# A change to a kernel

A Trainium2 kernel in raw Bass. Each change is traced through the code before it is run; then its result is given, and at the end why.

## The inputs

From the reference program:

~~~python
kernel_name = 'mk_macaron_d1_jaxref_r4_9c28f5'
_drawn_inputs = setup_inputs
def setup_inputs(seed: int=0):
    np.random.seed(seed)
    _w = jnp.asarray
    def _L0_attn_setup():
        import jax, jax.numpy as jnp
        import numpy as np
        E = 256
        HID = 256
        H = 16
        D = HID // H
        ROPE_BASE = 10000.0
        def _rope(t):
            S = t.shape[2]
            inv_freq = 1.0 / ROPE_BASE ** (jnp.arange(0, D, 2, dtype=jnp.float32) / D)
            ang = jnp.arange(S, dtype=jnp.float32)[:, None] * inv_freq[None, :]
            cos, sin = (jnp.cos(ang), jnp.sin(ang))
            t1, t2 = (t[..., 0::2], t[..., 1::2])
            r1 = t1 * cos - t2 * sin
            r2 = t1 * sin + t2 * cos
            return jnp.stack([r1, r2], axis=-1).reshape(t.shape).astype(t.dtype)
        key = jax.random.key(seed)
        ks = jax.random.split(key, 7)
        sc_in = 1.0 / np.sqrt(E)
        sc_hid = 1.0 / np.sqrt(HID)
        return {'x': jax.random.normal(ks[0], (2, 512, E), dtype=jnp.float32), 'Wq': jax.random.normal(ks[1], (HID, E), dtype=jnp.float32) * sc_in, 'Wk': jax.random.normal(ks[2], (HID, E), dtype=jnp.float32) * sc_in, 'Wv': jax.random.normal(ks[3], (HID, E), dtype=jnp.float32) * sc_in, 'bv': jax.random.normal(ks[4], (HID,), dtype=jnp.float32) * sc_in, 'Wo': jax.random.normal(ks[5], (E, HID), dtype=jnp.float32) * sc_hid, 'bo': jax.random.normal(ks[6], (E,), dtype=jnp.float32) * sc_hid}
    _L0_attn_in = _L0_attn_setup()
    def _L0_ffn_setup():
        import jax, jax.numpy as jnp
        import numpy as np
        import math
        BETA = 0.9
        THRESHOLD = 1.0
        NUM_STEPS = 5
        ALPHA = 2.0
        @jax.custom_vjp
        def spike_fn(u):
            return (u > 0).astype(u.dtype)
        def _spike_fwd(u):
            return (spike_fn(u), u)
        def _spike_bwd(u, g):
            s = jnp.pi / 2.0 * ALPHA * u
            return (g * (ALPHA / 2.0) / (1.0 + s * s),)
        spike_fn.defvjp(_spike_fwd, _spike_bwd)
        key = jax.random.key(seed)
        k1, k2, k3 = jax.random.split(key, 3)
        n_embd = 256
        x = jax.random.normal(k1, (4, 512, n_embd), dtype=jnp.float32)
        W_fc = jax.random.normal(k2, (4 * n_embd, n_embd), dtype=jnp.float32) / math.sqrt(n_embd)
        W_proj = jax.random.normal(k3, (n_embd, 4 * n_embd), dtype=jnp.float32) / math.sqrt(4 * n_embd)
        return {'x': x, 'W_fc': W_fc, 'W_proj': W_proj}
    _L0_ffn_in = _L0_ffn_setup()
    _d = {'L0_attn_x': _L0_attn_in['x'], 'L0_attn_Wq': _L0_attn_in['Wq'], 'L0_attn_Wk': _L0_attn_in['Wk'], 'L0_attn_Wv': _L0_attn_in['Wv'], 'L0_attn_bv': _L0_attn_in['bv'], 'L0_attn_Wo': _L0_attn_in['Wo'], 'L0_attn_bo': _L0_attn_in['bo'], 'L0_ffn_W_fc': _L0_ffn_in['W_fc'], 'L0_ffn_W_proj': _L0_ffn_in['W_proj']}
    _x0 = _d['L0_attn_x']
    _d['L0_attn_x'] = jax.random.normal(jax.random.fold_in(jax.random.key(seed), 1), (2, 2048, 256), dtype=_x0.dtype)
    del _x0
    return _d
def setup_inputs(seed=0):
    import zlib
    import numpy as np
    out = dict(_drawn_inputs(seed))
    spreads = {}
    factors = {}
    for name, (base, spread) in spreads.items():
        noise = np.random.default_rng([zlib.crc32(name.encode()), seed]).standard_normal(out[name].shape)
        drawn = base * np.exp(spread * noise) if base else spread * noise
        out[name] = jnp.asarray(drawn.astype(out[name].dtype))
    for name, factor in factors.items():
        out[name] = (out[name] * factor).astype(out[name].dtype)
    return out
~~~

## The kernel

This version passes the check below. Parts that the changes do not touch are left out, as marked.

~~~python
import concourse.bass as bass
from concourse import mybir
from contextlib import ExitStack
F32 = mybir.dt.float32
F32R = mybir.dt.float32r
BF16 = mybir.dt.bfloat16
ALU = mybir.AluOpType
ACT = mybir.ActivationFunctionType
AX = mybir.AxisListType
P = 128
E = 256
EC = E // P
F = 1024
FC = F // P
B = 2
S = 2048
TOK = B * S
CH = 512
T = CH // P
NC = TOK // CH
H = 16
D = 16
G = 4
NG = H // G
EPS = 1e-5
BETA = 0.9
THRESHOLD = 1.0
STEPS = 5
HB = 3
LAG = 2
QS, KS = (0, 0, 1, 1, 0, 2), (0, 1, 0, 1, 2, 0)
NT = len(QS)
KR = NT * D
KC = KR + 3
NEG = -3.0e38
def ffn_phase(nc, first, src, dst, w, io):
    tag = "a" if first else "c"
    with ExitStack() as ctx:
        def sb(name, shape, dt=F32):
            return ctx.enter_context(nc.sbuf_tensor(f"{name}_{tag}", shape, dt))
        def pb(name, shape, dt=F32):
            return ctx.enter_context(nc.psum_tensor(f"{name}_{tag}", shape, dt))
        def sem(name):
            return ctx.enter_context(nc.semaphore(f"{name}_{tag}"))
        PN = 3 * E if first else E
# ... lines 46 to 96 left out
        CONSTS = 16 * (4 if first else 2)
        SP = 3 * (STEPS - 1) + 1
        def rows(ap, c):
            return ap[bass.ds(c * CH, CH), :].rearrange("(t p) e -> p t e", p=P)
        def pipeline(eng, body):
            lo, hi, end = (3, NC - 1, NC + 2) if first else (2, NC - 1, NC + 1)
            def at(it, n):
                body(it, n + 1 < NC, n < NC, 1 <= n <= NC, first and n >= 2)
            for n in range(lo):
                at(n, n)
            with eng.Fori(lo, hi) as it:
                at(it, lo)
            for n in range(hi, end):
                at(n, n)
        block = ctx.enter_context(nc.Block())
        @block.sync
        def _(sp):
            sp.dma_start(ident[:, :], w["ident"]).then_inc(s["const_in"], 16)
            sp.dma_start(bias[:, :], w["bv" if first else "bo"].partition_broadcast(P)).then_inc(s["const_in"], 16)
            if first:
                for tab, name in ((cosb, "cos"), (sinb, "sin")):
# ... lines 118 to 126 left out
            def body(it, pre, ffn, post, tail):
                if pre:
                    if first:
                        sp.wait_ge(s["pre_norm"], it + 1)
                    else:
                        sp.wait_ge(s["xb_done"], it + 1)
                        sp.wait_ge(s["a_T"], it + 1)
                        sp.dma_start(ain[:, :, :], rows(io["attn"], it + 1)).then_inc(s["a_in"], 16)
                    sp.dma_start(xin[:, :, :], rows(src, it + 1)).then_inc(s["x_in"], 16)
                if post:
                    m = it - 1
                    sp.wait_ge(s["sum_done"], m + 1)
                    sp.dma_start(rows(dst, m), xsum[:, :, :]).then_inc(s["sum_out"], 16)
                if first and ffn:
                    sp.dma_start(xres[:, :, :], rows(src, it)).then_inc(s["res_in"], 16)
                if tail:
                    j = it - 2
                    sp.wait_ge(s["fill_evac"], 6 * j + 6)
                    for a in range(3):
                        sp.dma_start(io["qkT"][a].rearrange("(k p) n -> p k n", p=P)[:, :, bass.ds(j * CH, CH)],
                                     qkT[:, a, :, :]).then_inc(s["qkT_out"], 16)
                if first and post:
                    sp.wait_ge(s["v_evac"], it)
                    sp.dma_start(rows(io["v"], it - 1), v[:, :, :]).then_inc(s["v_out"], 16)
# ... lines 151 to 157 left out
            def std(which, c, l):
                act.wait_ge(s[which + "_var"], c + 1)
                act.activation(l[:, 1, :], l[:, 0, :], ACT.Sqrt).then_inc(s[which + "_std"], 1)
            def high(which, c, hi):
                act.wait_ge(s[which + "_T"], c + 1)
                act.activation(hi[:, :, :], tps[:, :, :], ACT.Copy).then_inc(s[which + "_hi"], 1)
            def parts_evac(j, k):
                act.wait_ge(s["fill_done"], 6 * j + k + 1)
                if k == 0:
                    act.wait_ge(s["qkT_out"], 48 * j)
                act.activation(qkT[:, k // 2, 2 * (k % 2):2 * (k % 2) + 2, :],
                               gpsb[k % 2].rearrange("p (k n) -> p k n", k=2), ACT.Copy).then_inc(s["fill_evac"], 1)
            def body(it, pre, ffn, post, tail):
                j = it - 2
                for f in range(FC):
                    if ffn:
                        n = it * FC + f
                        act.wait_ge(s["up_done"], n + 1)
                        if f >= 2 or post:
                            act.wait_ge(s["sq_done"], n - 1)
                        act.activation(relu[:, f % 2, :], ups[:, f % 2, :], ACT.Relu).then_inc(s["relu_done"], 1)
                        act.wait_ge(s["relu_done"], n + 1)
                        if f >= HB or post:
                            act.wait_ge(s["down_done"], n - HB + 1)
                        act.activation(h_hi[:, f % HB, :], relu[:, f % 2, :], ACT.Square).then_inc(s["hi_done"], 1)
                    if first and post and f == 3:
                        std("mid", it - 1, mln)
                    if first and pre and f == 4:
                        std("pre", it + 1, ln)
                    if tail and f == 4:
                        act.wait_ge(s["rope_done"], 2 * T * (j + 1))
                        act.wait_ge(s["fill_done"], 6 * j)
                        act.activation(parts[:, 0, :, :], rq[:, :, :], ACT.Copy).then_inc(s["p0_done"], 1)
                    if tail and f == 5:
                        act.wait_ge(s["rest_done"], j + 1)
                        act.activation(parts[:, 1, :, :], rest[:, :, :], ACT.Copy).then_inc(s["p1_done"], 1)
                    if first and post and f == 6:
                        act.wait_ge(s["qk_done"], T * (it - 1))
                        high("mid", it - 1, mT_hi)
                    if not first and pre and f == 3:
                        act.wait_ge(s["o_done"], it + 1)
                        act.wait_ge(s["a_T"], it + 2)
                        act.activation(mT_hi[:, :, :], tps[:, :, :], ACT.Copy).then_inc(s["a_hi"], 1)
                    if not first and pre and f == 6:
                        std("pre", it + 1, ln)
                if pre:
                    act.wait_ge(s["up_done"], FC * it + FC)
                    high("pre", it + 1, xT_hi)
                if tail:
                    parts_evac(j, 0)
                if ffn:
                    act.wait_ge(s["down_done"], FC * it + FC)
                    act.wait_ge(s["spike"], SP * it)
                    act.activation(y[:, :, :], yps[:, :, :], ACT.Copy).then_inc(s["y_evac"], 1)
                if tail:
                    for k in range(1, 6):
                        parts_evac(j, k)
                if first and post:
                    for t in range(T):
                        act.wait_ge(s["qk_done"], T * (it - 1) + t + 1)
                        if t == 0:
                            act.wait_ge(s["rope_done"], 2 * T * (it - 1))
                        act.activation(qk[:, t, :], gps[:, t % 2, :], ACT.Copy).then_inc(s["qk_evac"], 1)
# ... lines 221 to 232 left out
        def _(dve):
            def norm_stats(which, c, x, st, m, l):
                for t in range(T):
                    dve.bn_stats(st[:, t, :], x[:, t, :]).then_inc(s[which + "_stats"], 1)
                dve.wait_ge(s[which + "_stats"], T * c + T)
                dve.sem_inc(passed[1], 1)
                for t in range(T):
                    dve.bn_aggr(m[:, t, :], st[:, t, :]).then_inc(s[which + "_aggr"], 1)
                dve.wait_ge(s[which + "_aggr"], T * c + T)
                dve.tensor_scalar(l[:, 0, :], m[:, :, 1], EPS, None, ALU.add).then_inc(s[which + "_var"], 1)
# ... lines 243 to 259 left out
            def low(which, c, hi, lo):
                dve.wait_ge(s[which + "_hi"], c + 1)
                dve.tensor_tensor(lo[:, :, :], tps[:, :, :], hi[:, :, :].bitcast(F32), ALU.subtract)\
                   .then_inc(s[which + "_evac"], 1)
# ... lines 264 to 286 left out
            def sum_(c):
                dve.wait_ge(s["count_T"], c + 1)
                if first:
                    dve.wait_ge(s["res_in"], 16 * (c + 1))
                else:
                    dve.wait_ge(s["res_done"], c + 1)
                dve.wait_ge(s["sum_out"], 16 * c)
                dve.scalar_tensor_tensor(out=xsum[:, :, :].rearrange("p t e -> p (t e)"), in0=gpsb[0],
                                         scalar=0.5 / STEPS, in1=xres[:, :, :].rearrange("p t e -> p (t e)"),
                                         op0=ALU.mult, op1=ALU.add).then_inc(s["sum_done"], 1)
            def attn_sum(c):
                dve.wait_ge(s["o_done"], c + 1)
                dve.wait_ge(s["xb_done"], c + 1)
                dve.wait_ge(s["kept"], c)
                dve.tensor_tensor(x2[:, :, :].rearrange("p t e -> p (t e)"), gps[:, :, :].rearrange("p g n -> p (g n)"),
                                  xb[:, :, :].rearrange("p t e -> p (t e)"), ALU.add).then_inc(s["x2_done"], 1)
                dve.wait_ge(s["x2_done"], c + 1)
            def body(it, pre, ffn, post, tail):
                j = it - 2
                for f in range(FC):
                    if ffn:
                        n = it * FC + f
                        dve.wait_ge(s["sq_done"], n + 1)
                        dve.wait_ge(s["hi_done"], n + 1)
                        if f >= HB or post:
                            dve.wait_ge(s["down_done"], n - HB + 1)
                        dve.tensor_tensor(h_lo[:, f % HB, :], hsq[:, f % 2, :], h_hi[:, f % HB, :].bitcast(F32),
                                          ALU.subtract).then_inc(s["lo_done"], 1)
                    if first:
                        if post and f == 2:
                            sum_(it - 1)
                            dve.wait_ge(s["sum_done"], it)
                            norm_stats("mid", it - 1, xsum, mstats, mmv, mln)
                        if post and f == 3:
                            norm("mid", it - 1, xsum, xm, mmv, mln)
                        if pre and f == 4:
                            dve.wait_ge(s["x_in"], 16 * (it + 2))
                            norm_stats("pre", it + 1, xin, stats, mv, ln)
                        if pre and f == 5:
                            norm("pre", it + 1, xin, xn, mv, ln)
                        if tail and f == 4:
                            dve.wait_ge(s["p0_done"], j + 1)
                            dve.tensor_tensor(rest[:, :, :], rq[:, :, :], parts[:, 0, :, :], ALU.subtract)\
                               .then_inc(s["rest_done"], 1)
                        if tail and f == 5:
                            dve.wait_ge(s["p1_done"], j + 1)
                            dve.tensor_tensor(parts[:, 2, :, :], rest[:, :, :], parts[:, 1, :, :], ALU.subtract)\
                               .then_inc(s["p2_done"], 1)
                        if post and f == 6:
                            low("mid", it - 1, mT_hi, mT_lo)
                    else:
                        if post and f < 5:
                            spikes(it - 1, 3 * f, min(3 * f + 3, SP))
                        if pre and f == 3:
                            low("a", it + 1, mT_hi, mT_lo)
                        if pre and f == 5:
                            attn_sum(it + 1)
                            norm_stats("pre", it + 1, x2, stats, mv, ln)
                        if pre and f == 6:
                            norm("pre", it + 1, x2, xn, mv, ln)
                        if post and f == 7:
                            sum_(it - 1)
                if pre:
                    low("pre", it + 1, xT_hi, xT_lo)
                if first and ffn:
                    spikes(it, 0, SP)
                if first and post:
                    dve.wait_ge(s["v_done"], it)
                    dve.wait_ge(s["v_out"], 16 * (it - 1))
                    dve.tensor_tensor(v[:, :, :], tps[:, :, :].rearrange("p c (t e) -> p (c t) e", e=E),
                                      bias[:, :].unsqueeze(1).broadcast_to([P, T, E]), ALU.add)\
                       .then_inc(s["v_evac"], 1)
            for i, (st, hi, lo) in enumerate(split):
                dve.wait_ge(s["w_hi"], i + 1)
                dve.tensor_tensor(lo, st, hi.bitcast(F32), ALU.subtract).then_inc(s["w_lo"], 1)
            if first:
                dve.wait_ge(s["x_in"], 16)
                norm_stats("pre", 0, xin, stats, mv, ln)
                norm("pre", 0, xin, xn, mv, ln)
            else:
                low("a", 0, mT_hi, mT_lo)
                attn_sum(0)
# ... lines 369 to 373 left out
        def _(pool):
            def rope(j, t):
# ... lines 376 to 378 left out
                def table(tab):
                    return tab[:, bass.ds(T * j + t, 1), :, :].rearrange("p o k i -> p (o k) i").unsqueeze(2)\
                        .broadcast_to([P, 2, H, D // 2])
                for n, (half, tab) in enumerate(((0, cosb), (1, sinb), (0, sinb), (1, cosb))):
                    pool.tensor_tensor(prod[:, n, :].rearrange("p (k h i) -> p k h i", k=2, h=H), x[:, :, :, :, half],
                                       table(tab), ALU.mult).then_inc(s["rope_mul"], 1)
# ... lines 385 to 387 left out
                p4 = prod[:, :, :].rearrange("p n (h i) -> p n h i", i=D // 2)
                pool.tensor_tensor(o[:, :, :, 0], p4[:, 0], p4[:, 1], ALU.subtract).then_inc(s["rope_done"], 1)
                pool.tensor_tensor(o[:, :, :, 1], p4[:, 2], p4[:, 3], ALU.add).then_inc(s["rope_done"], 1)
                pool.wait_ge(s["rope_done"], 2 * (T * j + t + 1))
            def add_bias(c):
                pool.wait_ge(s["x_in"], 16 * (c + 1))
                pool.wait_ge(s["x2_done"], c)
                pool.tensor_tensor(xb[:, :, :], xin[:, :, :], bias[:, :].unsqueeze(1).broadcast_to([P, T, E]), ALU.add)\
                    .then_inc(s["xb_done"], 1)
            def keep(it, ffn, post):
                if post:
                    pool.wait_ge(s["kept"], it)
                    pool.wait_ge(s["sum_done"], it - 1)
                    pool.sem_inc(passed[0], 1)
                    pool.tensor_copy(xres[:, :, :], xmid[:, :, :]).then_inc(s["res_done"], 1)
                    pool.wait_ge(s["res_done"], it)
                if ffn:
                    pool.wait_ge(s["x2_done"], it + 1)
                    pool.sem_inc(passed[0], 1)
                    pool.tensor_copy(xmid[:, :, :], x2[:, :, :]).then_inc(s["kept"], 1)
            def body(it, pre, ffn, post, tail):
                for f in range(FC):
                    if ffn:
                        n = it * FC + f
                        pool.wait_ge(s["relu_done"], n + 1)
                        if f >= 2 or post:
                            pool.wait_ge(s["lo_done"], n - 1)
                        pool.tensor_tensor(hsq[:, f % 2, :], relu[:, f % 2, :], relu[:, f % 2, :], ALU.mult)\
                            .then_inc(s["sq_done"], 1)
                    if tail and f < T:
                        rope(it - 2, f)
                    if not first and f == 0:
                        keep(it, ffn, post)
                    if not first and pre and f == 1:
                        add_bias(it + 1)
            pool.wait_ge(s["const_in"], CONSTS)
            if first:
                pool.wait_ge(s["w_lo"], 3)
            else:
                add_bias(0)
            pipeline(pool, body)
        @block.tensor
        def _(pe):
            def up(it, f, post):
                n = it * FC + f
                if f == 0:
                    pe.wait_ge(s["pre_evac"], it + 1)
                if f >= 2 or post:
                    pe.wait_ge(s["relu_done"], n - 1)
                for i, (wt, x, c) in enumerate([(a, b, c) for c in range(EC) for a, b in
                                                ((up_hi, xT_hi), (up_hi, xT_lo), (up_lo, xT_hi))]):
                    last = pe.matmul(ups[:, f % 2, :], wt[:, c, f * P:(f + 1) * P], x[:, c, :],
                                     start=(i == 0), stop=(i == 3 * EC - 1))
                last.then_inc(s["up_done"], 1)
            def down(it, f):
                if f == 0:
                    pe.wait_ge(s["y_evac"], it)
                pe.wait_ge(s["lo_done"], it * FC + f + 1)
                for c in range(EC):
                    for i, (wt, h) in enumerate(((down_hi, h_hi), (down_hi, h_lo), (down_lo, h_hi))):
                        last = pe.matmul(yps[:, c, :], wt[:, f, c * P:(c + 1) * P], h[:, f % HB, :],
                                         start=(f == 0 and i == 0), stop=(f == FC - 1 and i == 2))
                last.then_inc(s["down_done"], 1)
            def turn(x, done):
                for t in range(T):
                    for c in range(EC):
                        last = pe.transpose(tps[:, c, t * P:(t + 1) * P], x[:, t, c * P:(c + 1) * P], ident[:, :])
                last.then_inc(s[done], 1)
            def count_turn(c, pre):
                pe.wait_ge(s["spike"], SP * (c + 1))
                pe.wait_ge(s["sum_done"], c)
                if first:
                    pe.wait_ge(s["qk_evac"], T * c)
                elif pre:
                    pe.wait_ge(s["x2_done"], c + 3)
                for t in range(T):
                    for k in range(EC):
                        last = pe.transpose(gpsb[0][:, t * E + k * P:t * E + (k + 1) * P],
                                            count[:, k, t * P:(t + 1) * P], identb[:, :])
                last.then_inc(s["count_T"], 1)
# ... lines 468 to 480 left out
            def project(out, t, c0, c1):
                for i, (wt, x, c) in enumerate([(a, b, c) for c in range(EC) for a, b in
                                                ((proj_hi, mT_hi), (proj_hi, mT_lo), (proj_lo, mT_hi))]):
                    last = pe.matmul(out, x[:, c, t * P:(t + 1) * P], wt[:, c, c0:c1],
                                     start=(i == 0), stop=(i == 3 * EC - 1))
                return last
            def attn_turn(c):
                pe.wait_ge(s["a_in"], 16 * (c + 1))
                pe.wait_ge(s["pre_evac"], c)
                turn(ain, "a_T")
            def attn_out(c, post):
                pe.wait_ge(s["a_evac"], c + 1)
                if post:
                    pe.wait_ge(s["sum_done"], c - 2)
                for t in range(T):
                    last = project(gps[:, t // 2, (t % 2) * E:(t % 2 + 1) * E], t, 0, E)
                last.then_inc(s["o_done"], 1)
            def body(it, pre, ffn, post, tail):
                j, m = it - 2, it - 1
                for f in range(FC):
                    if ffn:
                        up(it, f, post)
                    if first and post and f == 2:
                        count_turn(m, pre)
                    if first and post and f == 5:
                        pe.wait_ge(s["mid_norm"], it)
                        pe.wait_ge(s["v_evac"], m)
                        if ffn:
                            pe.wait_ge(s["pre_evac"], it + 1)
                        turn(xm, "mid_T")
                    if not first and pre and f == 2:
                        attn_turn(it + 1)
                    if not first and pre and f == 4:
                        attn_out(it + 1, post)
                    if not first and post and f == 6:
                        count_turn(m, pre)
                    if ffn and f >= LAG:
                        down(it, f - LAG)
                if pre:
                    pe.wait_ge(s["pre_norm"], it + 2)
                    if first:
                        pe.wait_ge(s["mid_evac"], it)
                    else:
                        pe.wait_ge(s["a_evac"], it + 2)
                    turn(xn, "pre_T")
                if ffn:
                    down(it, FC - 2)
                if tail:
                    fill(j, 0, post)
                if ffn:
                    down(it, FC - 1)
                if tail:
                    fill(j, 1)
                if first and post:
                    pe.wait_ge(s["mid_evac"], it)
                    if pre:
                        pe.wait_ge(s["pre_evac"], it + 2)
                    for t in range(T):
                        last = project(tps[:, t // 2, (t % 2) * E:(t % 2 + 1) * E], t, 2 * E, 3 * E)
                        if tail and t % 2 == 1:
                            fill(j, 2 + t // 2)
                    last.then_inc(s["v_done"], 1)
                    if tail:
                        fill(j, 4)
                        fill(j, 5)
                    for t in range(T):
                        if t < 2:
                            if tail:
                                pe.wait_ge(s["fill_evac"], 6 * j + 5 + t)
                        else:
                            pe.wait_ge(s["qk_evac"], T * m + t - 1)
                        if t == 0:
                            pe.wait_ge(s["sum_done"], it)
                        project(gps[:, t % 2, :], t, 0, 2 * E).then_inc(s["qk_done"], 1)
                elif tail:
                    for k in range(2, 6):
                        fill(j, k)
            pe.wait_ge(s["const_in"], CONSTS)
            pe.wait_ge(s["identb_ok"], 1)
            pe.wait_ge(s["w_lo"], 3)
            if not first:
                attn_turn(0)
                attn_out(0, False)
            pe.wait_ge(s["pre_norm"], 1)
            turn(xn, "pre_T")
            pipeline(pe, body)
def attention_phase(nc, w, io):
    with ExitStack() as ctx:
        def sb(name, shape, dt=F32):
            return ctx.enter_context(nc.sbuf_tensor(name, shape, dt))
        def pb(name, shape, dt=F32):
            return ctx.enter_context(nc.psum_tensor(name, shape, dt))
        def sem(name):
            return ctx.enter_context(nc.semaphore(name))
        KB = S // P
        NJ = S // CH
        PAIRS = B * NG // 2
        PBUF = 4
        VW = 32
        qT = [sb(f"qT{p}", [P, NJ, G, CH], BF16) for p in range(2)]
        kT = [sb(f"kT{p}", [P, G, S], BF16) for p in range(2)]
        v_in = [sb(f"v_in{p}", [P, KB, G * D]) for p in range(2)]
        v_w = [sb(f"v_w{p}", [P, KB, G, VW]) for p in range(2)]
        probs = sb("probs", [P, PBUF, G, CH])
        ident, identb = sb("ident_b", [P, P]), sb("identb_b", [P, P], BF16)
        mask, maskb = sb("mask_b", [P, P]), sb("maskb", [P, P], BF16)
        maxes = sb("maxes", [P, G, T, NJ])
        negmax, negrest = sb("negmax", [P, G * T]), sb("negrest", [P, G * T])
        negparts = sb("negparts", [P, P // (G * T), G * T], BF16)
        shiftT = sb("shiftT", [3 * G * T, P], BF16)
        osum = sb("osum", [P, CH])
        denom = sb("denom", [P, T * G])
        att = sb("att", [P, T, G * D])
        s_ps = [pb(f"s_ps{p}", [P, 2, CH]) for p in range(2)]
        m_ps = pb("m_ps", [P, 2, CH])
        o_ps = pb("o_ps", [P, CH])
        t_ps = pb("t_ps", [P, CH])
        const_in, const_ok, ones_ok = sem("const_in_b"), sem("const_ok_b"), sem("ones_ok")
        qk_in = [sem(f"qk_in{p}") for p in range(2)]
        vs_in = [sem(f"vs_in{p}") for p in range(2)]
        v_ready, s_done, exp_done, diag_done, pv_done = (sem(n) for n in (
            "v_ready", "s_done", "exp_done", "diag_done", "pv_done"))
        max_done, max_read, neg_done, neg_step, neg_turned, neg_out, shift_in = (sem(n) for n in (
            "max_done", "max_read", "neg_done", "neg_step", "neg_turned", "neg_out", "shift_in"))
        neg_zero = sem("neg_zero")
        passed = sem("passed_b")
        o_read, o_turned, denom_done, att_done, att_out = (sem(n) for n in (
            "o_read", "o_turned", "denom_done", "att_done", "att_out"))
        def step_no(n, j):
            return NJ * n + j
        def exp_units(n, j, i):
            return 80 * n + 4 * j * (j + 1) + 2 * i
        def key_blocks(n, j, i):
            return 40 * n + 2 * j * (j + 1) + i
        SLOTS = NJ * (NJ + 1) * T // 2
        UNITS = [(j, t, h, k, CH if k < j else P * (t + 1))
                 for j in range(NJ) for t in range(T) for h in range(G) for k in range(j + 1)]
        MAX_FROM, MAX_TO = -18, 21
        def place_units():
            cost = [u[4] + 110 for u in UNITS]
            room = []
            for s in range(MAX_FROM, MAX_TO):
                j, b = [(j, b) for j in range(NJ) for b in range(T * j + T)][s % SLOTS]
                room.append(1 + T - max(0, b - T * j))
            slots, done, full, u = {}, 0, 0, 0
            for s, r in zip(range(MAX_FROM, MAX_TO), room):
                full += r * sum(cost) / sum(room)
                slots[s] = []
                while u < len(UNITS) and (done + cost[u] / 2 <= full):
                    slots[s].append(u)
                    done += cost[u]
                    u += 1
            assert u == len(UNITS)
            return slots
        unit_slots = place_units()
        found = [max(s for s in unit_slots for u in unit_slots[s] if UNITS[u][0] == m) for m in range(NJ)]
        TURN, OUT = 1, 2
        turn_slots = {f + TURN: m for m, f in enumerate(found)}
        out_slots = {f + OUT: m for m, f in enumerate(found)}
        SUM = 3
        sum_slots = [2 * j * (j + 1) + SUM for j in range(NJ)]
        def due(slots, s):
            return [(ahead, slots[x]) for ahead, x in ((0, s), (1, s - SLOTS)) if x in slots]
        def turns_before_sum(j):
            return sum(x <= sum_slots[j] for x in turn_slots) + sum(SLOTS + x <= sum_slots[j] for x in turn_slots)
        def sums_before_turn(m):
            x = found[m] + TURN
            return sum(y < x for y in sum_slots) - sum(y >= x + SLOTS for y in sum_slots) - 1
        LOADS = 16 * NT * (NJ + 1)
        FREE_P, FREE_S, FREE_M = PBUF, 2, 2
        def wait(eng, sem, value):
            if not isinstance(value, int) or value > 0:
                eng.wait_ge(sem, value)
        def preceding(dn, j):
            return (dn, j - 1) if j else (dn - 1, NJ - 1)
        def exists(i, dn):
            return not isinstance(i, int) or 2 * i + dn < B * NG
        def steps(eng, body):
            turn = [(dn, j) for dn in range(2) for j in range(NJ)][2:] + [(2, 0), (2, 1)]
            body(0, 0, 0, False)
            body(0, 0, 1, False)
            with eng.Fori(0, PAIRS - 1) as i:
                for dn, j in turn:
                    body(i, dn, j, False)
            for dn, j in turn[:-2]:
                body(PAIRS - 1, dn, j, (dn, j) == (1, NJ - 1))
        def place(i, dn):
            i, dn = i + dn // 2, dn % 2
            return (i // 2) * S, ((i % 2) * 2 + dn) * (G * D)
        block = ctx.enter_context(nc.Block())
        @block.sync
        def _(sp):
            sp.dma_start(ident[:, :], w["ident"]).then_inc(const_in, 16)
            sp.dma_start(mask[:, :], w["mask"]).then_inc(const_in, 16)
            def load(i, dn, terms):
                tok, row = place(i, dn)
                p = dn % 2
                for m in terms:
                    q, k = (io["qkT"][a, bass.ds(row + first, G * D), bass.ds(tok, S)] for a, first in
                            ((QS[m], 0), (KS[m], E)))
                    for j in range(NJ):
                        sp.dma_start(qT[p][D * m:D * (m + 1), j, :, :],
                                     q[:, j * CH:(j + 1) * CH].rearrange("(h d) t -> d h t", d=D))\
# ... lines 684 to 689 left out
            def shift(i, dn, j):
                n = 2 * i + dn
                sp.wait_ge(neg_out, step_no(n, j) + 1)
                for a in range(3):
                    sp.dma_start(qT[dn % 2][KR + a:KR + a + 1, j, :, :],
                                 shiftT[a * G * T:(a + 1) * G * T, :]).then_inc(shift_in, 16)
            def body(i, dn, j, final):
                n = 2 * i + dn
                if j < 3 and exists(i, dn + 1):
                    if j == 0 and (dn > 0):
                        sp.wait_ge(s_done, exp_units(n, 0, 0))
                        sp.wait_ge(v_ready, n)
                    load(i, dn + 1, (2 * j, 2 * j + 1))
                for b in range(T * j + T):
                    if b == SUM and (dn, j) != (0, 0):
                        store(i, *preceding(dn, j))
                    for ahead, m in due(out_slots, key_blocks(0, j, b)):
                        if exists(i, dn + ahead):
                            shift(i, dn + ahead, m)
                if final:
                    store(i, dn, j)
            def store(i, dn, j):
                tok, row = place(i, dn)
                sp.wait_ge(att_done, step_no(2 * i + dn, j) + 1)
                sp.dma_start(io["attn"][bass.ds(tok + j * CH, CH), bass.ds(row, G * D)]
                             .rearrange("(t p) n -> p t n", p=P), att[:, :, :]).then_inc(att_out, 16)
            load(0, 0, range(NT))
            for x in range(MAX_FROM, 0):
                if x in out_slots:
                    shift(0, 0, out_slots[x])
            steps(sp, body)
            sp.wait_ge(att_out, 16 * NJ * B * NG)
        @block.gpsimd
        def _(pool):
# ... lines 724 to 730 left out
            def body(i, dn, j, final):
                n = 2 * i + dn
                for a in range(T):
                    pool.wait_ge(exp_done, FREE_S + exp_units(n, j, T * j + a + 1))
                    tile = probs[:, (T * j + a) % PBUF, :, P * a:P * (a + 1)]
                    pool.sem_inc(passed, 1)
                    pool.affine_select(out=tile, in_=tile, compare_op=ALU.is_ge, fill=0.0, base=0,
                                       pattern=[[0, G], [1, P]], channel_multiplier=-1).then_inc(diag_done, 1)
            steps(pool, body)
        @block.scalar
        def _(act):
# ... lines 742 to 745 left out
            def widen(i, dn):
                act.wait_ge(vs_in[dn % 2], 16 * (i + dn // 2 + 1))
                act.activation(v_w[dn % 2][:, :, :, 0:D].rearrange("p k h d -> p (k h) d"),
                               v_in[dn % 2][:, :, :].rearrange("p k (h d) -> p (k h) d", d=D), ACT.Copy)\
                    .then_inc(v_ready, 1)
            def read_sum(i, dn, j):
                n = 2 * i + dn
                act.wait_ge(pv_done, FREE_P + key_blocks(n, j, T * j + T))
                act.wait_ge(o_turned, step_no(n, j))
                act.activation(osum[:, :], o_ps[:, :], ACT.Copy).then_inc(o_read, 1)
            def body(i, dn, j, final):
                n = 2 * i + dn
                for b in range(T * j + T):
                    off = max(0, b - T * j) * P
                    act.wait_ge(pv_done, key_blocks(n, j, b) + 1)
                    for hp in range(2):
                        act.wait_ge(s_done, exp_units(n, j, b) + hp + 1)
                        act.activation(probs[:, b % PBUF, 2 * hp:2 * hp + 2, off:CH], s_ps[hp][:, :, off:CH], ACT.Exp)\
                           .then_inc(exp_done, 1)
                    if b == 1 and (dn, j) != (0, 0):
                        read_sum(i, *preceding(dn, j))
                if j == 1 and exists(i, dn + 1):
                    widen(i, dn + 1)
                if final:
                    read_sum(i, dn, j)
            act.wait_ge(ones_ok, 6)
            widen(0, 0)
            steps(act, body)
        @block.vector
        def _(dve):
            dve.sem_inc(max_read, FREE_M)
            dve.memset(negparts[:, :, :], 0.0).then_inc(neg_zero, 1)
            dve.wait_ge(neg_zero, 1)
            def unit(i, dn, u):
                n = 2 * i + dn
                j, t, h, k, width = UNITS[u]
                dve.wait_ge(max_done, len(UNITS) * n + u + 1)
                dve.tensor_reduce(maxes[:, h, t, k:k + 1], m_ps[:, u % 2, 0:width], AX.X, ALU.max)\
                   .then_inc(max_read, 1)
            def negate(i, dn, j):
                n = 2 * i + dn
                t = step_no(n, j)
                dve.wait_ge(max_read, FREE_M + len(UNITS) * n + 8 * (j + 1) * (j + 2))
                dve.tensor_reduce(negmax[:, :], maxes[:, :, :, 0:j + 1].rearrange("p h t k -> p (h t) k"), AX.X,
                                  ALU.max, negate=True).then_inc(neg_step, 1)
                dve.wait_ge(neg_step, 4 * t + 1)
                wait(dve, neg_turned, t)
                dve.tensor_copy(negparts[:, 0, :], negmax[:, :]).then_inc(neg_step, 1)
                dve.wait_ge(neg_step, 4 * t + 2)
                dve.tensor_tensor(negrest[:, :], negmax[:, :], negparts[:, 0, :], ALU.subtract).then_inc(neg_step, 1)
                dve.wait_ge(neg_step, 4 * t + 3)
                dve.tensor_copy(negparts[:, 1, :], negrest[:, :]).then_inc(neg_step, 1)
                dve.wait_ge(neg_step, 4 * t + 4)
                dve.tensor_tensor(negparts[:, 2, :], negrest[:, :], negparts[:, 1, :], ALU.subtract).then_inc(neg_done, 1)
            def send(i, dn, j):
                t = step_no(2 * i + dn, j)
                dve.wait_ge(neg_turned, t + 1)
                wait(dve, shift_in, 48 * t)
                dve.tensor_copy(shiftT[:, :], t_ps[:, 0:P // 2].bitcast(BF16)[0:3 * G * T, :]).then_inc(neg_out, 1)
            def normalise(i, dn, j):
                n = 2 * i + dn
                t = step_no(n, j)
                dve.wait_ge(o_turned, t + 1)
                sums = t_ps[:, :].rearrange("p (g w) -> p g w", w=VW)
                dve.reciprocal(denom[:, :].unsqueeze(2), sums[:, :, D:D + 1]).then_inc(denom_done, 1)
                dve.wait_ge(denom_done, t + 1)
                dve.wait_ge(att_out, 16 * t)
                dve.tensor_tensor(att[:, :, :].rearrange("p t (h d) -> p (t h) d", d=D), sums[:, :, 0:D],
                                  denom[:, :].unsqueeze(2).broadcast_to([P, T * G, D]), ALU.mult)\
                   .then_inc(att_done, 1)
            def slot(i, dn, x, ahead):
                for u in unit_slots.get(x, []):
                    unit(i, dn + ahead, u)
                    if u + 1 == len(UNITS) or UNITS[u + 1][0] > UNITS[u][0]:
                        negate(i, dn + ahead, UNITS[u][0])
                if x in out_slots:
                    send(i, dn + ahead, out_slots[x])
            def body(i, dn, j, final):
                for b in range(T * j + T):
                    x = key_blocks(0, j, b)
                    slot(i, dn, x, 0)
                    if exists(i, dn + 1):
                        slot(i, dn, x - SLOTS, 1)
                    if b == SUM and (dn, j) != (0, 0):
                        normalise(i, *preceding(dn, j))
                if final:
                    normalise(i, dn, j)
            for x in range(MAX_FROM, 0):
                slot(0, 0, x, 0)
            steps(dve, body)
        @block.tensor
        def _(pe):
            pe.sem_inc(pv_done, FREE_P)
            def find(i, dn, u):
                n = 2 * i + dn
                j, t, h, k, width = UNITS[u]
                if u == 0:
                    pe.wait_ge(qk_in[dn % 2], LOADS * (i + dn // 2 + 1))
                pe.wait_ge(max_read, len(UNITS) * n + u + 1)
                q = qT[dn % 2][0:KR, j, h, t * P:(t + 1) * P]
                mm = pe.matmul(m_ps[:, u % 2, 0:width], q, kT[dn % 2][0:KR, h, k * CH:k * CH + width],
                               start=True, stop=(k < j))
                if k == j:
                    mm = pe.matmul(m_ps[:, u % 2, width - P:width], identb[:, :], maskb[:, :], start=False, stop=True)
                mm.then_inc(max_done, 1)
            def turn_max(i, dn, j):
                n = 2 * i + dn
                wait(pe, att_done, NJ * n + sums_before_turn(j))
                wait(pe, neg_out, step_no(n, j))
                pe.wait_ge(neg_done, step_no(n, j) + 1)
                pe.transpose(t_ps[:, 0:P // 2].bitcast(BF16), negparts[:, :, :].rearrange("p a c -> p (a c)"),
                             identb[:, :]).then_inc(neg_turned, 1)
            def turn_sum(i, dn, j, final=False):
                n = 2 * i + dn
                wait(pe, att_done, step_no(n, j))
                turned = NJ * (n + (j + 1) // NJ) + turns_before_sum((j + 1) % NJ)
                if exists(i, dn + 1):
                    pe.wait_ge(neg_out, turned)
                else:
                    pe.wait_ge(neg_out, min(turned, NJ * B * NG))
                pe.wait_ge(o_read, step_no(n, j) + 1)
                for t in range(T):
                    mm = pe.transpose(t_ps[:, t * P:(t + 1) * P], osum[:, t * P:(t + 1) * P], ident[:, :])
                mm.then_inc(o_turned, 1)
            def scores(i, dn, j, b, hp):
                n = 2 * i + dn
                off = max(0, b - T * j) * P
                if b == 0 and hp == 0:
                    pe.wait_ge(shift_in, 48 * (step_no(n, j) + 1))
                pe.wait_ge(exp_done, exp_units(n, j, b) + hp + 1)
                for h in range(2):
                    mm = pe.matmul(s_ps[hp][:, h, off:CH], kT[dn % 2][0:KC, 2 * hp + h, b * P:(b + 1) * P],
                                   qT[dn % 2][0:KC, j, 2 * hp + h, off:CH], start=True, stop=True)
                mm.then_inc(s_done, 1)
            def products(i, dn, j, b, half):
                n = 2 * i + dn
                off = max(0, b - T * j) * P
                if half == 0 and b == 0:
                    pe.wait_ge(o_read, step_no(n, j))
                    if j == 0:
                        pe.wait_ge(v_ready, n + 1)
                if half == 0 and b < T * j:
                    pe.wait_ge(exp_done, FREE_S + exp_units(n, j, b + 1))
                elif half == 0:
                    pe.wait_ge(diag_done, T * step_no(n, j) + b - T * j + 1)
                cut = CH if b == 0 else max(off, CH // 2)
                start, end = (off, cut) if half == 0 else (cut, CH)
                if start < end:
                    for h in range(G):
# ... lines 895 to 898 left out
            def body(i, dn, j, final):
                last = T * j + T
                for b in range(last):
                    x = key_blocks(0, j, b)
                    aheads = (0, 1) if exists(i, dn + 1) else (0,)
                    units = [(ahead, u) for ahead in aheads for u in unit_slots.get(x - SLOTS * ahead, [])]
                    turns = [(ahead, m) for ahead, m in due(turn_slots, x) if ahead in aheads]
                    def some(quarter):
                        for ahead, u in units[len(units) * quarter // 4:len(units) * (quarter + 1) // 4]:
                            find(i, dn + ahead, u)
                    some(0)
                    scores(i, dn, j, b, 0)
                    some(1)
                    scores(i, dn, j, b, 1)
                    some(2)
                    for ahead, m in turns:
                        turn_max(i, dn + ahead, m)
                    for half in range(2):
                        if b >= 2:
                            products(i, dn, j, b - 2, half)
                        elif (dn, j) != (0, 0):
                            pdn, pj = preceding(dn, j)
                            products(i, pdn, pj, T * pj + T - 2 + b, half)
                        if half == 0:
                            some(3)
                    if b == SUM and (dn, j) != (0, 0):
                        turn_sum(i, *preceding(dn, j))
                if final:
                    for b in (last - 2, last - 1):
                        for half in range(2):
                            products(i, dn, j, b, half)
                    turn_sum(i, dn, j, True)
            pe.wait_ge(const_ok, 2)
            pe.wait_ge(ones_ok, 6)
            for x in range(MAX_FROM, 0):
                for u in unit_slots[x]:
                    find(0, 0, u)
                if x in turn_slots:
                    turn_max(0, 0, turn_slots[x])
            steps(pe, body)
def build(nc, x, w, out):
    x1 = nc.dram_tensor("x1", (TOK, E), F32, kind="Internal").ap()
    v = nc.dram_tensor("v_tok", (TOK, E), F32, kind="Internal").ap()
    qkT = nc.dram_tensor("qkT_parts", (3, 2 * E, TOK), BF16, kind="Internal").ap()
    attn = nc.dram_tensor("attn_tok", (TOK, E), F32, kind="Internal").ap()
    ffn_phase(nc, True, x, x1, w, {"v": v, "qkT": qkT})
    attention_phase(nc, w, {"v": v, "qkT": qkT, "attn": attn})
    ffn_phase(nc, False, x1, out, w, {"attn": attn})
def kernel(L0_attn_x, L0_attn_Wq, L0_attn_Wk, L0_attn_Wv, L0_attn_bv, L0_attn_Wo, L0_attn_bo, L0_ffn_W_fc,
# ... lines 948 to 955 left out
    def table(t):
        return np.tile(np.concatenate([t * scale, t], axis=1).astype(f32), (B, 1))
# ... lines 958 to 969 left out
    }
    arrays = {k: np.ascontiguousarray(a) for k, a in arrays.items()}
    nc = bacc.Bacc("TRN2", target_bir_lowering=False, num_devices=1)
    w = {k: nc.dram_tensor(f"in_{k}", a.shape, F32, kind="ExternalInput").ap() for k, a in arrays.items()}
    out = nc.dram_tensor("out", (TOK, E), F32, kind="ExternalOutput").ap()
    build(nc, w["x"], w, out)
    r = run_bass_kernel_spmd(nc, [{f"in_{k}": a for k, a in arrays.items()}], core_ids=[0])
    return r.results[0]["out"].reshape(B, S, E)
~~~

## The check

Each version is built for the chip and then run in the instruction-level simulator with its race detector on. The run must end, and the outputs must be finite and agree with the reference within bounds. A version can fail by a data race, a semaphore race, a deadlock, NaN or inf, wrong values, a read of memory that it has not written, or a refusal by the build. The simulator fills memory that was never written with NaN and refuses most reads of bytes that still belong to an earlier tile.

## Change 1, to the kernel above

~~~diff
--- before.py
+++ after.py
@@ -584,7 +584,7 @@
         probs = sb("probs", [P, PBUF, G, CH])
         ident, identb = sb("ident_b", [P, P]), sb("identb_b", [P, P], BF16)
         mask, maskb = sb("mask_b", [P, P]), sb("maskb", [P, P], BF16)
-        maxes = sb("maxes", [P, G, T, NJ])
+        maxes = sb("maxes", [P, 2, G, T, NJ])
         negmax, negrest = sb("negmax", [P, G * T]), sb("negrest", [P, G * T])
         negparts = sb("negparts", [P, P // (G * T), G * T], BF16)
         shiftT = sb("shiftT", [3 * G * T, P], BF16)
@@ -633,7 +633,21 @@
             assert u == len(UNITS)
             return slots
         unit_slots = place_units()
-        found = [max(s for s in unit_slots for u in unit_slots[s] if UNITS[u][0] == m) for m in range(NJ)]
+        NEG_OPS = 5
+        def vector_items():
+            items, pending = {}, []
+            for s in sorted(unit_slots):
+                items[s] = []
+                for u in unit_slots[s]:
+                    items[s].append(("unit", u))
+                    if u + 1 == len(UNITS) or UNITS[u + 1][0] > UNITS[u][0]:
+                        pending = [(UNITS[u][0], k) for k in range(NEG_OPS)]
+                    if pending:
+                        items[s].append(("negate", pending.pop(0)))
+            items[s] += [("negate", x) for x in pending]
+            return items
+        vector_slots = vector_items()
+        found = [max(s for s in vector_slots if ("negate", (m, NEG_OPS - 1)) in vector_slots[s]) for m in range(NJ)]
         TURN, OUT = 1, 2
         turn_slots = {f + TURN: m for m, f in enumerate(found)}
         out_slots = {f + OUT: m for m, f in enumerate(found)}
@@ -780,23 +794,29 @@
                 n = 2 * i + dn
                 j, t, h, k, width = UNITS[u]
                 dve.wait_ge(max_done, len(UNITS) * n + u + 1)
-                dve.tensor_reduce(maxes[:, h, t, k:k + 1], m_ps[:, u % 2, 0:width], AX.X, ALU.max)\
+                dve.tensor_reduce(maxes[:, j % 2, h, t, k:k + 1], m_ps[:, u % 2, 0:width], AX.X, ALU.max)\
                    .then_inc(max_read, 1)
-            def negate(i, dn, j):
+            def negate(i, dn, j, k):
                 n = 2 * i + dn
                 t = step_no(n, j)
-                dve.wait_ge(max_read, FREE_M + len(UNITS) * n + 8 * (j + 1) * (j + 2))
-                dve.tensor_reduce(negmax[:, :], maxes[:, :, :, 0:j + 1].rearrange("p h t k -> p (h t) k"), AX.X,
-                                  ALU.max, negate=True).then_inc(neg_step, 1)
-                dve.wait_ge(neg_step, 4 * t + 1)
-                wait(dve, neg_turned, t)
-                dve.tensor_copy(negparts[:, 0, :], negmax[:, :]).then_inc(neg_step, 1)
-                dve.wait_ge(neg_step, 4 * t + 2)
-                dve.tensor_tensor(negrest[:, :], negmax[:, :], negparts[:, 0, :], ALU.subtract).then_inc(neg_step, 1)
-                dve.wait_ge(neg_step, 4 * t + 3)
-                dve.tensor_copy(negparts[:, 1, :], negrest[:, :]).then_inc(neg_step, 1)
-                dve.wait_ge(neg_step, 4 * t + 4)
-                dve.tensor_tensor(negparts[:, 2, :], negrest[:, :], negparts[:, 1, :], ALU.subtract).then_inc(neg_done, 1)
+                if k == 0:
+                    dve.wait_ge(max_read, FREE_M + len(UNITS) * n + 8 * (j + 1) * (j + 2))
+                    dve.tensor_reduce(negmax[:, :], maxes[:, j % 2, :, :, 0:j + 1].rearrange("p h t k -> p (h t) k"), AX.X,
+                                      ALU.max, negate=True).then_inc(neg_step, 1)
+                elif k == 1:
+                    dve.wait_ge(neg_step, 4 * t + 1)
+                    wait(dve, neg_turned, t)
+                    dve.tensor_copy(negparts[:, 0, :], negmax[:, :]).then_inc(neg_step, 1)
+                elif k == 2:
+                    dve.wait_ge(neg_step, 4 * t + 2)
+                    dve.tensor_tensor(negrest[:, :], negmax[:, :], negparts[:, 0, :], ALU.subtract).then_inc(neg_step, 1)
+                elif k == 3:
+                    dve.wait_ge(neg_step, 4 * t + 3)
+                    dve.tensor_copy(negparts[:, 1, :], negrest[:, :]).then_inc(neg_step, 1)
+                else:
+                    dve.wait_ge(neg_step, 4 * t + 4)
+                    dve.tensor_tensor(negparts[:, 2, :], negrest[:, :], negparts[:, 1, :], ALU.subtract)\
+                       .then_inc(neg_done, 1)
             def send(i, dn, j):
                 t = step_no(2 * i + dn, j)
                 dve.wait_ge(neg_turned, t + 1)
@@ -814,10 +834,11 @@
                                   denom[:, :].unsqueeze(2).broadcast_to([P, T * G, D]), ALU.mult)\
                    .then_inc(att_done, 1)
             def slot(i, dn, x, ahead):
-                for u in unit_slots.get(x, []):
-                    unit(i, dn + ahead, u)
-                    if u + 1 == len(UNITS) or UNITS[u + 1][0] > UNITS[u][0]:
-                        negate(i, dn + ahead, UNITS[u][0])
+                for kind, what in vector_slots.get(x, []):
+                    if kind == "unit":
+                        unit(i, dn + ahead, what)
+                    else:
+                        negate(i, dn + ahead, *what)
                 if x in out_slots:
                     send(i, dn + ahead, out_slots[x])
             def body(i, dn, j, final):
~~~

### Trace

1. The diff, hunk by hunk.
   - `maxes` grows to `[P, 2, G, T, NJ]`, 256 more bytes per partition.
   - New `NEG_OPS`, `vector_items()` and `vector_slots`. `found` is now the slot holding the fifth negate op, which moves `turn_slots`, `out_slots`, `sums_before_turn` and `turns_before_sum`.
   - `unit` writes `maxes[:, j % 2, ...]`. `negate` takes `k` and issues one of five ops on `negmax`, `negrest`, `negparts`, with `neg_step`, `neg_turned`, `neg_done`.
   - `slot` walks `vector_slots`, with `send` still last, keyed by `out_slots`.

2. Op order. The last unit of a j sets `pending` to five ops and pops k=0 at once; each later unit pops one more. After the loop, `items[s] += ...` puts the four left for j=3 into slot 20. At least 32 units follow before the next j ends, so steps never mix. Every k runs exactly once per step, and `neg_step` still gets four increments per step. The waits 4t+1 to 4t+4 keep their meaning, since all increments come from this queue.

3. Can a unit of j+1 overwrite `maxes` while k=0 of j reads it? The Trainium skill (VectorE page) says the DRAIN does not make a same-engine read-after-write safe; this overwrite is treated alike here, and k=0 is no longer followed at once by its wait. Units of j+1 write half `(j+1) % 2`; k=0 reads half `j % 2`. Half `j % 2` is rewritten only by j+2, after k=1 has passed `wait_ge(neg_step, 4 * t + 1)`. Across heads, j=3 uses half 1 and the next j=0 half 0. Head n ends at slot 20 and head n+1 starts at slot 22 (-18+40). Closed.

4. Shapes. `maxes[:, j % 2, :, :, 0:j + 1]` is p, h, t, k with h stride 16 and t stride 4, so (h t) merges. The partition step is one row. k=0 waits for `FREE_M + 160n + 8(j+1)(j+2)`: for j=0 that is 2+16, all of its units. `negmax` is rewritten only after k=3 saw k=2 finish. `negparts` is rewritten after `neg_turned` reaches t, which follows `neg_done` and so covers the last read of `negrest`. Closed.

5. Where do the slots land? Costs per j: 6880, 16832, 26784, 36736, total 87232. Rooms: slot -18 has 3, -17 has 2, -16 to -4 have 5 each, then 4, 3, 2 (79 through slot -1). Slots 0 to 3 have 5, 4, 3, 2 (93), 4 to 8 have 5 each (118), 9 to 11 have 4, 3, 2 (127), 12 to 20 have 5 each (172). One room is worth 507.16.

6. Last unit of each j (cost 622), placed when done + 311 is at most `full`.
   - j=0: 6569, 12.95 rooms, slot -15 (15 rooms, 7607). One more unit fits there (7191), the next needs 7621. So k=0,1 fall in -15 and k=2,3,4 in -14. `found[0]` = -14, formerly -15.
   - j=1: 23401, 46.14 rooms, slot -8 (50 rooms, 25358). Three more units fit (24023, 24645, 25075); the next needs 25505. k=4 falls in -7. `found[1]` = -7, formerly -8.
   - j=2: 50185, 98.95 rooms, above slot 4's 98, so slot 5 (103 rooms, 52238). The next three 622 units need 50807, 51429, 52051 and fit; the 238 unit needs 52481 and does not. k=4 falls in slot 6. `found[2]` = 6, formerly 5.
   - j=3: 171.39 rooms, slot 20. `found[3]` = 20, unchanged.

7. Hence `turn_slots` keys are -13, -6, 7, 21 (before: -14, -7, 6, 21), and `out_slots` keys are -12, -5, 8, 22 (before: -13, -6, 7, 22). `sum_slots` is 3, 7, 15, 27. The turn for m=2 now sits in slot 7, exactly a sum slot, and its send is one slot later. Does the `t_ps` hand-over survive that coincidence?

8. PE at slot 7 (j=1, b=3), first head n=0. `turn_max(0, 0, 2)` comes first. `sums_before_turn(2)` with x=7: one sum slot below 7, none at or above 47, minus 1 gives 0, so that wait is skipped. `neg_out` needs 2, met by sends at -12 and -5. `neg_done` needs 3, met by k=4 in slot 6. The transpose into `t_ps` issues.

9. Then, same slot, `if b == SUM` calls `turn_sum(0, 0, 0)`. `turned = NJ * (0 + 1 // 4) + turns_before_sum(1)`. `turns_before_sum(1)` counts keys <= 7: -13, -6 and 7, giving 3; the shifted keys 27, 34, 47, 61 add none. So PE runs `pe.wait_ge(neg_out, 3)` before the transposes that increment `o_turned`.

10. DVE at slot 7: `slot(0, 0, 7, 0)` runs units but no send, since 7 is not in `out_slots`. The ahead slot is -33, empty. `b == SUM` then calls `normalise(0, 0, 0)`, starting with `dve.wait_ge(o_turned, 1)`. The third `neg_out` increment is in `send(0, 0, 2)`, at slot 8, behind this wait on the same queue. `neg_out` is 2.

11. Could another increment break the cycle? `neg_out` is incremented only in `send`, and `o_turned` only in `turn_sum`; `step_no(0, 0)` is 0, so exactly the first sum is needed. PE waits for a DVE instruction behind the DVE's wait, and the DVE waits for a PE instruction behind PE's. With the old keys, send(2) was in slot 7 and `slot()` ran before `normalise`, so `neg_out` reached 3 first. The cycle is new and independent of timing.

12. Other places. Sum slot 3 (first in j=0) is skipped for the first head. Slots 15 and 27 meet no turn, and their turns have been sent by 8 and 22. SP's `shift` for m=2 follows slot 8's send and never gets its semaphore. `fill`, `kernel`, `load`, `norm`, `rope`, `spikes` and part of `products` are left out; none is printed as touching `neg_out` or `o_turned`. `maxes` adds only 256 bytes.

13. Weighing: the double buffering and split ops hold. The one fault is the turn for m=2 landing in sum slot 7, with its send in slot 8. It is met in `body(0, 0, 1, False)` of the first head, on every schedule. The forecast is a deadlock between TensorE (`neg_out` >= 3) and VectorE (`o_turned` >= 1).

Verdict before the run: it deadlocks (chance of passing: 3 in 100).

### Result

The version deadlocked.

~~~text
DeadlockException: Deadlock detected!
simulate(): machine quiescent with 8 timeline(s) still parked — deadlock:
  Core 0: PE waits for DVE, DVE waits for PE.
  The program has branches, so an instruction said to be still to come may never run.
  Core 0: PE is stuck at I-8109 (EventSemaphore, just before kernel.py:889): neg_out (Sem177) is 2 and must be >= 3. DVE I-5621 (TensorCopy, kernel.py:824) would add 1, but comes 9 instructions after I-5605, where DVE is stuck; 13 more instructions would add to it.
  Core 0: DVE is stuck at I-5605 (Reciprocal, kernel.py:830): o_turned (Sem182) is 0 and must be >= 1. PE I-8113 (Matmult, kernel.py:889) would add 1, but comes 4 instructions after I-8109, where PE is stuck; 15 more instructions would add to it.
  Core 0: PL is stuck at I-3688 (EventSemaphore, just before kernel.py:751): exp_done (Sem169) is 18 and must be >= 20. ACT I-4004 (Activation, kernel.py:777) would add 1, but ACT is stuck at it; 303 more instructions would add to it.
  Core 0: ACT is stuck at I-4004 (Activation, kernel.py:777): s_done (Sem168) is 16 and must be >= 17. PE I-8118 (Matmult, kernel.py:898) would add 1, but comes 7 instructions after I-8109, where PE is stuck; 303 more instructions would add to it.
  Core 0: SP is stuck at I-3214 (DMACopy, kernel.py:728): att_done (Sem184) is 0 and must be >= 1. DVE I-5608 (TensorTensor, kernel.py:833) would add 1, but comes 2 instructions after I-5605, where DVE is stuck; 15 more instructions would add to it.
~~~

## Trying a fix

Steps 9 to 11 found this: `neg_out` 2 of 3 stops PE in `turn_sum`, while `o_turned` 0 of 1 stops DVE in `normalise`. Contrary to step 12, key -13 plus `SLOTS` also hits sum slot 27, with its send in 28. `SUM = 2` clears both, moving all users together.

~~~diff
--- before.py
+++ after.py
@@ -652,5 +652,5 @@
         turn_slots = {f + TURN: m for m, f in enumerate(found)}
         out_slots = {f + OUT: m for m, f in enumerate(found)}
-        SUM = 3
+        SUM = 2
         sum_slots = [2 * j * (j + 1) + SUM for j in range(NJ)]
         def due(slots, s):
~~~

Sums move to slots 2, 6, 14 and 26; turns in 7, 21, 27 and 34 are sent in 8, 22, 28 and 35, so no sum falls between a turn and its send. The helper counts follow `SUM`. At b = 2 `products` already waits for the same `o_read`, and `read_sum` sits at b = 1, so no new cycle appears. Left-out lines and the untested split remain the risk. Chance of passing: 92 in 100.

The patched version passed the check.

The pass confirms that `SUM = 2` ends the deadlock and that nothing behind it fails the check; it was not run on a chip. The patch cures the fault and keeps the whole change. It gives up a slot between `read_sum` and `turn_sum`, and the turns for m=0 and m=2 now follow one more `normalise`. No run tested slot 27 alone. Nothing rejects a later clash: an assertion beside `out_slots` could.

## Why change 1 failed

The deciding rule comes from the code: two in-order queues deadlock when each waits for an increment behind the other's wait. `turns_before_sum` counts a turn in the sum's own slot, so its send must stand before that slot's `normalise`. The old keys gave this: turn 6 with send 7, and -14 with -13, whose send, shifted, is in slot 27. A chip would hang as well (not run).

The trace in hindsight. The forecast was right and by the real cause. Steps 7 to 11 decided it, and the slot sums of steps 5 and 6 recount correctly.

Step 12 is false: "Slots 15 and 27 meet no turn". Key -13 shifted by 40 is 27, as step 9 itself lists. There `turns_before_sum(3)` is 4 + 1 = 5, while the fifth send would come at slot 28, behind `normalise` in slot 27: a second cycle of the same kind (not run, hidden by the first). Step 13's "The one fault" is therefore one of two. The patched version has neither. Its pass supports the closings of steps 2 to 4 in the simulator. No finding rested on left-out lines.

To carry over. When a change moves a production point that hand-placed slots derive from, recompute every slot, the ones shifted by the loop period included. For every turn that a sum's wait counts, check that the send stands in VectorE's queue before the wait for that sum.
